# A change to a kernel

A Trainium2 kernel in raw Bass for eight cores. Each change is traced through the code before it is run; then its result is given, and at the end why.

## The kernel

This version passes the check below. Parts that the changes do not touch are left out, as marked.

~~~python
from contextlib import ExitStack
import numpy as np
import concourse.bass as bass
from concourse import mybir
F32 = mybir.dt.float32
F32R = mybir.dt.float32r
ALU = mybir.AluOpType
ACT = mybir.ActivationFunctionType
AX = mybir.AxisListType
B, T, D, R = 4, 1024, 128, 64
E, HF = 8, 256
NH, HD = 16, 8
ST = 4
MASK = -10000.0
FAR = -1.0e38
EPS = 1e-5
N_CORES = 8
HALVES = N_CORES // B
P = 128
OWN = T // HALVES
NO = OWN // P
NG = OWN // ST
NTL = NO + 1
TOK = NTL * P
# ... lines 25 to 33 left out
KW = 2 * NG + P
HG = 4
GH = NH // HG
# ... lines 37 to 43 stand in the diff
PACK1 = dict(wrep=2 * NH * 32, wv=D, wf=2 * D, dft=3 * D, cproj=D, bqk=2 * HG, bv=D)
def columns(pack):
    at, out = 0, {}
# ... lines 47 to 50 left out
class Chain:
    def __init__(self, eng, sem):
        self.eng, self.sem, self.n = eng, sem, 0
    def __call__(self, ins):
        self.n += 1
        ins.then_inc(self.sem, 1)
        self.eng.wait_ge(self.sem, self.n)
# ... lines 58 to 76 stand in the diff
GAP_STEPS = [("V", 0, 0), ("K", 1, 0), ("K", 1, 1), ("K", 2, 0)]
def late_steps():
# ... lines 79 to 106 stand in the diff
DVE_PIECE = PIECE[0, 2]
def fill_banks():
# ... lines 109 to 120 stand in the diff
class Walk:
    def run(self, do, steps):
        for step in steps:
            self.step = step
            do(self, *step)
    def fills(self):
        return FILL_OF[self.step]
    def misc(self):
        return FILLS[self.fills()][0]
    def of_bank(self):
        return FILLS[self.fills()][1]
    def piece(self):
        return PIECE[self.step[1:]]
def build(nc, a, out):
    with ExitStack() as ctx:
        def sb(name, shape, dt=F32):
            return ctx.enter_context(nc.sbuf_tensor(name, shape, dt))
        def sem(name):
            return ctx.enter_context(nc.semaphore(name))
        banks = ctx.enter_context(nc.psum_tensor("banks", [P, 8, 512], F32))
        bank = [banks[:, i, :] for i in range(8)]
# ... lines 142 to 146 left out
        e_ = {k: early[:, v] for k, v in early_at.items()}
        w = {k: pack0[:, v] for k, v in pack0_at.items()}
        w1 = {k: pack1[:, v] for k, v in pack1_at.items()}
        ident = e_["ident"]
# ... lines 151 to 155 left out
        xst, gsum = sb("xst", [P, NX, D]), sb("gsum", [P, 3, D])
        ones = sb("ones", [P, 512])
        xnT, z, zs = sb("xnT", [P, TOK]), sb("z", [P, TOK]), sb("zs", [P, TOK])
# ... lines 159 to 165 stand in the diff
        L, Lh, Ll = sb("L", [P, 6 * R]), sb("Lh", [P, 7 * R], F32R), sb("Ll", [P, 7 * R], F32R)
        zh, zl = sb("zh", [P, TOK], F32R), sb("zl", [P, TOK], F32R)
        woT, bb = sb("woT", [P, D]), sb("bb", [P, 2])
# ... lines 169 to 175 left out
        identr = sb("identr", [P, P], F32R)
# ... lines 177 to 179 left out
        wrep = w1["wrep"].rearrange("p (k h e) -> p k h e", k=2, h=NH)
        bqs, bl, lowq = sb("bqs", [P, HG]), sb("bl", [P, 2, HG]), sb("lowq", [P, 1])
        aT, G = sb("aT", [P, 2, D]), sb("G", [P, D])
# ... lines 183 to 216 stand in the diff
        scan_ready, z_ready = sem("scan_ready"), sem("z_ready")
        zh_ready, zl_ready, Ll_ready = sem("zh_ready"), sem("zl_ready"), sem("Ll_ready")
        set1_ps, set1_sb, set2_ps, set2_sb = sem("set1_ps"), sem("set1_sb"), sem("set2_ps"), sem("set2_sb")
        bb_ready, g_ps, g_sb = sem("bb_ready"), sem("g_ps"), sem("g_sb")
        lg_ps, dif_ready, tanh_ready, w9_ready = sem("lg_ps"), sem("dif_ready"), sem("tanh_ready"), sem("w9_ready")
        w9_ps, w9T_ready, lg_used = sem("w9_ps"), sem("w9T_ready"), sem("lg_used")
        r_ps, r_act, r_dve = sem("r_ps"), sem("r_act"), sem("r_dve")
        w1h_ready, w1l_ready, w1l1_ready = sem("w1h_ready"), sem("w1l_ready"), sem("w1l1_ready")
        h_ps, sil_ready, h_used = sem("h_ps"), sem("sil_ready"), sem("h_used")
        y_ps, y_used = sem("y_ps"), sem("y_used")
        xn2_ready, xn2_ps, xn2T_ready, xn2l_ready = sem("xn2_ready"), sem("xn2_ps"), sem("xn2T_ready"), sem("xn2l_ready")
# ... lines 228 to 235 stand in the diff
        oT_ready, f_ps, out_ready, out_done = sem("oT_ready"), sem("f_ps"), sem("out_ready"), sem("out_done")
        block = ctx.enter_context(nc.Block())
        cols = [slice(lo * P, hi * P) for lo, hi in CHUNKS]
# ... lines 239 to 241 left out
        def strided(lo, hi):
            return slice(TOK + lo // ST, TOK + min(hi, OWN) // ST)
        def every(lo, hi):
# ... lines 245 to 252 stand in the diff
        def pair(p):
            return slice(p * PW, (p + 1) * PW)
        def misc_full(eng, wk):
            eng.wait_ge(m_ps, wk.fills() + 1)
        @block.sync
        def _(sp):
            sp.dma_start(x[:, LN1[0], :], a["x"][:, LN1[0], :]).then_inc(x_in, 16)
            sp.dma_start(x[:, LN1[1], :], a["x"][:, LN1[1], :]).then_inc(xo_in, 16)
            for e in range(E):
                sp.dma_start(experts[:, e, :], a["experts"][e]).then_inc(expert_in[e], 16)
                if e == 1:
                    sp.dma_start(pack0[:, 0:B1], a["pack0"][:, 0:B1]).then_inc(pack0_in, 16)
# ... lines 265 to 290 stand in the diff
            sp.wait_ge(out_done, 2 * 16)
        @block.scalar
        def _(act):
# ... lines 294 to 313 left out
            def layer1(wk, kind, g, i):
                if kind == "K":
                    misc_full(act, wk)
                    side, lo, hi = PIECES[g][i]
                    piece, n = wk.piece(), hi - lo
                    if piece >= SLOTS:
                        act.wait_ge(*converted(piece - SLOTS))
                    act.wait_ge(identr_ready, 4)
                    o = bank[wk.misc()][:, 0:n]
                    if piece == DVE_PIECE:
                        pass
                    elif side == "Q":
                        S.activation(kt[piece % SLOTS][:, 0:n], o, ACT.Identity, scale=SCALE, bias=bqs[:, g:g + 1])
                    else:
                        S.activation(kt[piece % SLOTS][:, 0:n], o, ACT.Identity, bias=w1["bqk"][:, HG + g:HG + g + 1])
                    k = "QK".index(side)
                    S.activation(hp[piece % SLOTS][:, 0:n], o, ACT.Identity, scale=(lowq[:, :], e_["low"][:, 1:2])[k],
                                 bias=bl[:, k, g:g + 1]).then_inc(hp_ready if piece == DVE_PIECE else m_used[wk.misc()], 1)
                elif kind == "V":
                    misc_full(act, wk)
                    at = 0
                    act.wait_ge(twice_ready, 2)
                    for lo, hi in V_SLOTS[i]:
                        n = (hi - lo) * D
                        last = S.activation(vaug[:, lo:hi, :, 0:HD], bank[wk.misc()][:, at:at + n]
                                            .rearrange("p (j h e) -> p j h e", h=NH, e=HD), ACT.Identity,
# ... lines 340 to 363 stand in the diff
            xh_out(0)
            high(1)
            xT_out(0)
# ... lines 367 to 375 left out
            def others():
                act.wait_ge(ln_ready, 2)
                for t in range(NTL, NX):
                    S.activation(xst[:, t, :], x[:, t, :], ACT.Identity, scale=ln[:, 5, t:t + 1],
                                 bias=ln[:, 6, t:t + 1]).then_inc(xno_ready, 1)
# ... lines 381 to 401 left out
            for c in range(2):
                n = width[c]
                for e in range(E):
# ... lines 405 to 438 left out
                    if c == 0 and e == E - 1:
# ... lines 440 to 442 left out
                        S.activation(mloc_r[:, :], mloc[:, :], ACT.Copy).then_inc(identr_ready, 1)
                        S.activation(lowq[:, :], e_["low"][:, 0:1], ACT.Copy, scale=SCALE)
                        S.activation(bl[:, 1, :], w1["bqk"][:, HG:2 * HG], ACT.Identity, scale=e_["low"][:, 1:2])
                        S.activation(bqs[:, :], w1["bqk"][:, 0:HG], ACT.Copy, scale=SCALE).then_inc(identr_ready, 1)
                        act.wait_ge(identr_ready, 3)
# ... lines 448 to 457 stand in the diff
                        xn2T_out(0)
                        act.wait_ge(shift_ps, 1)
                        S.activation(shift[:, :], bank[7][:, 0:D], ACT.Copy).then_inc(shift_sb, 1)
# ... lines 461 to 465 left out
            S.activation(aT[:, :, :], bank[0][:, 0:2 * D].rearrange("p (k n) -> p k n", k=2), ACT.Copy,
                         scale=1.0 / D).then_inc(g_sb, 1)
# ... lines 468 to 474 left out
        def _(pool):
            G_ = nc.gpsimd
            link = Chain(pool, g_chain)
            link(G_.memset(power[:, :], -0.5))
# ... lines 479 to 485 stand in the diff
            def low(e):
                pool.wait_ge(w1h_ready, e + 1)
                G_.tensor_tensor(W1l[e], experts[:, e, 0:2 * HF], W1h[e].bitcast(F32),
                                 ALU.subtract).then_inc(w1l_ready, 1)
# ... lines 490 to 503 left out
            def z_low(c):
                pool.wait_ge(zh_ready, c + 1)
                G_.tensor_tensor(zl[:, cols[c]], z[:, cols[c]], zh[:, cols[c]].bitcast(F32), ALU.subtract).then_inc(zl_ready, 1)
            z_low(0)
            low(5)
            low(6)
            z_low(1)
# ... lines 511 to 524 stand in the diff
                                      base=0, pattern=[[1, P]], channel_multiplier=-1))
                for lo, other in ((0, 64), (64, 0)):
                    last = G_.memset(mloc[lo:lo + 64, other:other + 64], FAR)
                link(last)
# ... lines 529 to 539 stand in the diff
                pool.wait_ge(twice_ready, 2)
                link(G_.tensor_copy(vaug[:, 2:, :, HD], twice[:, 1:2].unsqueeze(2).broadcast_to([P, NO, NH])))
                pool.sem_inc(mask_ready, 1)
# ... lines 543 to 552 stand in the diff
                                      fill=MASK, base=0, pattern=[[0, NO], [-1, P]], channel_multiplier=1))
                for lo, other in ((0, 64), (64, 0)):
                    last = G_.memset(mask1[lo:lo + 64, :, 2 * NG + other:2 * NG + other + 64], FAR)
# ... lines 556 to 564 left out
            masks_global()
            masks_local()
# ... lines 567 to 586 stand in the diff
                    G_.tensor_tensor(x[:, 0:NO, :], x[:, 0:NO, :], shift[:, :].unsqueeze(1).broadcast_to([P, NO, D]),
                                     ALU.add).then_inc(shifted, 1)
# ... lines 589 to 601 stand in the diff
            link = Chain(dve, d_chain)
            V = nc.vector
# ... lines 604 to 773 left out
            def layer1(wk, kind, g, i):
                if kind == "K" and wk.piece() == DVE_PIECE:
# ... lines 776 to 791 stand in the diff
                    misc_full(dve, wk)
                    V.tensor_tensor(x[:, lo:hi, :], x[:, lo:hi, :],
                                    bank[wk.misc()][:, 0:(hi - lo) * D].rearrange("p (t d) -> p t d", d=D),
                                    ALU.add).then_inc(m_used[wk.misc()], 1)
                elif kind == "A":
                    tile, n = 2 * (g % PAIRS) + i // 2, 4 * g + i
# ... lines 798 to 810 stand in the diff
                    top4 = mx[:, g % 2, :, :]
                    hi, lo = nm[:, g % 2, :, :, KQ], nm[:, g % 2, :, :, KQ + 1]
                    dve.wait_ge(a_used, 2 * GH * (g + 1))
                    V.tensor_scalar(hi, top4, -1.0, None, ALU.mult).then_inc(n_hi, 1)
                    dve.wait_ge(n_hi, g + 1)
                    V.scalar_tensor_tensor(out=lo, in0=top4, scalar=-1.0, in1=hi.bitcast(F32),
                                           op0=ALU.mult, op1=ALU.subtract).then_inc(n_ready, 1)
# ... lines 818 to 831 stand in the diff
                    heads, p = g // PAIRS, g % PAIRS
# ... lines 833 to 845 stand in the diff
            link(statistics2(1, *CHUNKS[1]))
            variance(slice(*CHUNKS[1]))
# ... lines 848 to 852 left out
        def _(pe):
            def mm(o, l, r_, first=True, last=True, **k):
                return pe.matmul(o, l, r_, start=first, stop=last, **k)
# ... lines 856 to 928 left out
            def layer1(wk, kind, g, i):
# ... lines 930 to 937 left out
                if kind == "K":
                    side, lo, hi = PIECES[g][i]
# ... lines 940 to 947 left out
                elif kind == "V":
                    pe.wait_ge(xn2T_ready, i + 1)
                    rows = [xn2T[:, s] for s in tiles]
                    rows = rows[0:3] if i == 0 else [rows[3], xn2T[:, ST - 1:OWN:ST], xn2T[:, OWN:TOK]]
                    for k, row in enumerate(rows):
                        last = mm(o[:, tiles[k]], row, w1["wv"])
                    last.then_inc(m_ps, 1)
                    values.append((m_used[wk.misc()], wk.of_bank() + 1))
# ... lines 956 to 1037 stand in the diff
                        pe.wait_ge(g_sb, 2)
                    pe.wait_ge(xn2T_ready, i + 1)
                    for t in range(lo, hi):
# ... lines 1041 to 1047 stand in the diff
                    turned[g] = (m_used[wk.misc()], wk.of_bank() + 1)
                elif kind == "F":
# ... lines 1050 to 1062 stand in the diff
                for e in range(E):
                    hidden(c, e)
                    if c == 0 and e == 0:
# ... lines 1066 to 1111 left out
                    if e or c:
                        down(*((c, e - 1) if e else (0, E - 1)))
                    if c == 1 and e == 0:
# ... lines 1115 to 1122 stand in the diff
                        mm(bank[7][:, 0:D], bvT[:, :], w1["cproj"], False, True).then_inc(shift_ps, 1)
                    if c == 1 and e == LN2_AT:
                        transposes2(0)
# ... lines 1126 to 1148 left out
    own = 1.0 / (half * OWN + np.arange(1, OWN + 1))
    other = 1.0 / ((1 - half) * OWN + ST * np.arange(1, NG + 1))
# ... lines 1151 to 1166 left out
    sp = {n[7:]: v for n, v in a.items() if n.startswith("L1_ffn_")}
    def rows(v, n=1):
# ... lines 1169 to 1189 left out
    for core in range(N_CORES):
        b, half = divmod(core, HALVES)
        made = constants(half)
        own, other = (l0["x"][b, h * OWN:(h + 1) * OWN] for h in (half, 1 - half))
        other = other.reshape(NG, ST, D)
        tiles = np.concatenate([own.reshape(NO, P, D).transpose(1, 0, 2), other[:, ST - 1:], other[:, :ST - 1]], 1)
# ... lines 1196 to 1207 left out
    for core in range(N_CORES):
        b, half = divmod(core, HALVES)
        y[b, half * OWN:(half + 1) * OWN] = got.results[core]["out_dram"].transpose(1, 0, 2).reshape(OWN, D)
    return y
~~~

## The check

Each version is built for the chip and then run in the instruction-level simulator with its race detector on. The run must end, and the outputs must be finite and agree with the reference within bounds. A version can fail by a data race, a semaphore race, a deadlock, NaN or inf, wrong values, a read of memory that it has not written, or a refusal by the build. The simulator fills memory that was never written with NaN and refuses most reads of bytes that still belong to an earlier tile.

## Change 1, to the kernel above

~~~diff
--- before.py
+++ after.py
@@ -37,7 +37,9 @@
 KQ = 3 * HD
 KM = KQ + 2
 KC = TOK + NG
-PARTS = ("local", "own", "other")
+KO = 26
+KB = 28
+PARTS = ("own", "other", "local")
 EARLY = dict(ident=P, Wr=E, br=E, desc=E, flag=1, nflag=1, otherm=1, low=2)
 PACK0 = dict(Winv=D, WO=D, WQ=D, WK=D, vb=3 * R, wb=3 * R, ub=2 * R, ut=R, xt=R, bias_b=1, bias_t=1, al_bi=1,
              al_tri=1, al_rows=1, b1=2 * HF // P * E)
@@ -58,19 +60,17 @@
 PAIRS = NO // 2
 UNITS = HG * PAIRS
 PW = 2 * P
-SETS = 2 * len(PARTS)
 MID = CHUNKS[0][1] * P
 PIECES = [[("Q", 0, MID), ("K", 0, MID), ("K", MID, TOK), ("Q", MID, OWN)],
           [("Q", 0, MID), ("K", 0, MID), ("K", MID, TOK), ("Q", MID, OWN)],
          [("Q", 0, MID), ("K", 0, MID), ("K", MID, TOK), ("Q", MID, OWN)],
          [("K", 0, OWN), ("K", OWN, TOK), ("Q", 0, OWN)]]
-KZ = 3
-MISC = "VYKMTU"
+MISC = "VYKMU"
 MB = 6
 LEAD_MB = (6, 7, 6, 7, 4, 5, 6, 7, 4, 5, 4, 7, 5, 6, 4)
-AB = ((0, 1), (2, 3))
-SB = (4, 5)
-END_SB = (1, 3, 4, 5)
+AB = (0, 1, 2)
+SB = (3, 4, 5)
+FB = (0, 1)
 OB = 7
 V_SLOTS = (((2, 5),), ((5, 6), (0, 2)))
 EARLY_STEPS = [("K", 0, 0), ("K", 0, 1)]
@@ -79,28 +79,24 @@
     steps = [("K", 0, 2), ("V", 0, 1), ("A", 0, 0), ("A", 0, 1), ("K", 0, 3), ("A", 0, 2), ("K", 1, 2), ("A", 0, 3),
              ("K", 1, 3), ("N", 0, 0), ("A", 1, 0), ("K", 2, 1), ("Y", 0, 0), ("M", 0, 0), ("A", 1, 1), ("K", 2, 3)]
     ends = [("K", 2, 2), ("K", 3, 0), ("K", 3, 1), ("K", 3, 2), ("Y", 0, 1)]
-    for u in range(UNITS - 1):
+    for u in range(UNITS):
         more = u + 1 < UNITS
+        steps += [("G", u, 0)]
         steps += [("A", u + 1, 2)] * more
-        steps += [("S", u, 0)]
+        steps += [("G", u, 1)]
         steps += [("A", u + 1, 3)] * more
-        steps += [("S", u, 1)]
         if u:
             steps += [("P", u - 1, i) for i in range(len(PARTS))] + [("O", u - 1, 0)]
-        steps += [("S", u, 2)]
+        steps += [("B", u, 0), ("L", u, 0)]
         steps += [("N", u + 1, 0), ("M", u + 1, 0)] * more
-        steps += [("S", u, 3)]
         steps += [("T", u - 1, 0)] * (u > 0)
-        steps += [("S", u, 4)]
+        steps += [("B", u, 1), ("L", u, 1)]
         if u + 2 < UNITS:
-            steps += [("A", u + 2, 0), ("S", u, 5), ("A", u + 2, 1)]
-        else:
-            steps += [("S", u, 5)]
+            steps += [("A", u + 2, 0), ("A", u + 2, 1)]
         steps += ends[u:u + 1]
     u = UNITS - 1
-    return steps + [("S", u, 0), ("S", u, 1)] + [("P", u - 1, i) for i in range(len(PARTS))] + \
-        [("O", u - 1, 0), ("S", u, 2), ("S", u, 3), ("T", u - 1, 0), ("P", u, 0), ("S", u, 4), ("S", u, 5), ("P", u, 1),
-         ("U", 0, 0), ("P", u, 2), ("F", 0, 0), ("O", u, 0), ("T", u, 0), ("U", 1, 0), ("F", 1, 0)]
+    return steps + [("U", 0, 0), ("P", u, 0), ("P", u, 1), ("F", 0, 0), ("P", u, 2), ("O", u, 0), ("T", u, 0), ("U", 1, 0),
+                    ("F", 1, 0)]
 STEPS = late_steps()
 ALL_STEPS = EARLY_STEPS + GAP_STEPS + STEPS
 PIECE = {step[1:]: n for n, step in enumerate(s for s in ALL_STEPS if s[0] == "K")}
@@ -109,12 +105,10 @@
     steps = sum(kind in MISC for kind, _, _ in ALL_STEPS)
     order = LEAD_MB + (MB,) * (steps - len(LEAD_MB))
     return [(b, order[:n].count(b)) for n, b in enumerate(order)]
-def score_bank(n):
-    k = n - UNITS * SETS + 2 * len(END_SB)
-    if k < 0:
-        return SB[n % len(SB)], n - len(SB)
-    return END_SB[k % len(END_SB)], n - len(END_SB) if k >= len(END_SB) - len(SB) else None
+def score_fills():
+    return {step: 2 * k for k, step in enumerate(s for s in STEPS if s[0] in "GL")}
 FILLS = fill_banks()
+SCORES = score_fills()
 FILL_OF = {step: n for n, step in enumerate(s for s in ALL_STEPS if s[0] in MISC)}
 FILLS_OF = {b: sum(f[0] == b for f in FILLS) for b in (4, 5, 6, 7)}
 SLOTS = 4
@@ -159,7 +153,7 @@
         carry = sb("carry", [P, 2])
         xh, xl = sb("xh", [P, TOK], F32R), sb("xl", [P, TOK], F32R)
         W1s = sb("W1s", [P, 2 * E, 2 * HF], F32R)
-        KE = GH * KC // (2 * HF)
+        KE = 6
         W1h, W1l = ([W1s[:, (k * KE + e) if e < KE else 2 * KE + k * (E - KE) + e - KE, :] for e in range(E)]
                     for k in range(2))
         UB, UTb = sb("UB", [P, D]), sb("UTb", [R + E + 1, D])
@@ -183,34 +177,34 @@
         mask1 = sb("mask1", [P, NO, KW])
         mloc, mloc_r = sb("mloc", [P, P]), sb("mloc_r", [P, P], F32R)
         bvT, shift = sb("bvT", [P, P]), sb("shift", [P, D])
-        rank, pick, twice = sb("rank", [P, P]), sb("pick", [P, P]), sb("twice", [P, 2])
+        rank, pick, twice = sb("rank", [P, P + 1]), sb("pick", [P, 2, P]), sb("twice", [P, 2])
         vall = sb("vaug", [P, (2 + NO) * NH * (HD + 1) + 32 - HD - 1])
         vaug = vall[:, 0:(2 + NO) * NH * (HD + 1)].rearrange("p (t h e) -> p t h e", t=2 + NO, h=NH)
         kt23, hp01 = sb("kt", [P, 2, 512]), sb("hp", [P, 2, 512], F32R)
         kt = [xst[:, :, :].rearrange("p (u t) d -> p u (t d)", u=2)[:, u, :] for u in range(2)] + \
              [kt23[:, u, :] for u in range(2)]
         hp = [hp01[:, u, :] for u in range(2)] + [W1s[:, 2 * KE + u, :] for u in range(2)]
-        qs, ks, qm = sb("qs", [P, HG, OWN], F32R), sb("ks", [P, 2, KC], F32R), sb("qm", [P, 2, PW], F32R)
-        kz0 = sb("kz", [P, GH, KC], F32R)
-        kz12 = W1s[:, 0:2 * KE, :].rearrange("p e n -> p (e n)").rearrange("p (k r c) -> p k r c", k=2, r=GH)
-        kz = [kz0[:, :, :], kz12[:, 0, :, :], kz12[:, 1, :, :]]
+        qs, ks0, qm = sb("qs", [P, HG, OWN], F32R), sb("ks", [P, KC], F32R), sb("qm", [P, 2, PW], F32R)
+        W1f = W1s[:, :, :].rearrange("p e n -> p (e n)")
+        km = W1f[:, 0:HG * 2 * PW].rearrange("p (g k c) -> p g k c", g=HG, k=2)
+        ks = [ks0[:, :]] + [W1f[:, HG * 2 * PW + g * KC:HG * 2 * PW + (g + 1) * KC] for g in range(HG - 1)]
+        marks, om = sb("marks", [P, 2, PW]), sb("om", [P, 1])
         junk, mx = sb("junk", [P, GH, KW]), sb("mx", [P, 2, 2, GH])
         nm = sb("nm", [P, 2, 2, GH, 32], F32R)
         rd = sb("rd", [P, 2, 2 * GH])
         free = experts[:, :, :].rearrange("p e n -> p (e n)")
-        pT = free[:, 0:8 * 512].rearrange("p (u q) -> p u q", u=8)
-        onum = free[:, 8 * 512:9 * 512].rearrange("p (u q) -> p u q", u=2)
-        on = free[:, 9 * 512:10 * 512].rearrange("p (t d) -> p t d", t=NO)
-        oT = free[:, 10 * 512:11 * 512].rearrange("p (k q) -> p k q", k=PAIRS)
+        pT = free.rearrange("p (k c) -> p k c", k=2)
+        onum, on = sb("onum", [P, 2, PW]), sb("on", [P, NO, D])
+        oT = sb("oT", [P, PAIRS, PW])
         xo_in, xh_ready, xn2h_ready = sem("xo_in"), sem("xh_ready"), sem("xn2h_ready")
         x_in, early_in, pack0_in, pack1_in = sem("x_in"), sem("early_in"), sem("pack0_in"), sem("pack1_in")
         small_in, rcount_in, b1_in = sem("small_in"), sem("rcount_in"), sem("b1_in")
         expert_in = [sem(f"expert_in{e}") for e in range(E)]
         g_chain, d_chain = sem("g_chain"), sem("d_chain")
         g_const, mask_ready, warm_ready = sem("g_const"), sem("mask_ready"), sem("warm_ready")
-        rank_ready, rank_ps, rows_ready, kz_copied = sem("rank_ready"), sem("rank_ps"), sem("rows_ready"), sem("kz_copied")
+        rank_ready, rank_ps, rows_ready = sem("rank_ready"), sem("rank_ps"), sem("rows_ready")
         shift_ps, shift_sb, shifted = sem("shift_ps"), sem("shift_sb"), sem("shifted")
-        twice_ready, strided_ready = sem("twice_ready"), sem("strided_ready")
+        twice_ready, t_used = sem("twice_ready"), sem("t_used")
         var_ready, root_ready = sem("var_ready"), sem("root_ready")
         ln_ready, xn_ready, xno_ready, gsum_ready = sem("ln_ready"), sem("xn_ready"), sem("xno_ready"), sem("gsum_ready")
         xT_ps, gT_ps, xT_ready, xl_ready = sem("xT_ps"), sem("gT_ps"), sem("xT_ready"), sem("xl_ready")
@@ -228,8 +222,8 @@
         wreph_ready, wrepl_ready, identr_ready = sem("wreph_ready"), sem("wrepl_ready"), sem("identr_ready")
         m_ps, m_used = sem("m_ps"), {b: sem(f"m_used{b}") for b in FILLS_OF}
         hp_ready = sem("hp_ready")
-        qk_ready, k_rows, kz_clear = sem("qk_ready"), [sem(f"k_rows{g}") for g in range(HG)], sem("kz_clear")
-        k0_ready = sem("k0_ready")
+        qk_ready, km_ready, t_ps = sem("qk_ready"), sem("km_ready"), sem("t_ps")
+        k0_ready, om_ready = sem("k0_ready"), sem("om_ready")
         a_ps, a_used, n_hi, n_ready, qm_ready = sem("a_ps"), sem("a_used"), sem("n_hi"), sem("n_ready"), sem("qm_ready")
         v_ready, s_ps, p_ready, p_used = sem("v_ready"), sem("s_ps"), sem("p_ready"), sem("p_used")
         on_ready, rd_ready, on_done = sem("on_ready"), sem("rd_ready"), sem("on_done")
@@ -245,8 +239,10 @@
             return slice(ST - 1, min(hi, OWN) - lo, ST)
         def converted(piece):
             if piece == DVE_PIECE:
-                return k0_ready, GH
+                return k0_ready, 1
             return qk_ready, piece + (piece < DVE_PIECE)
+        def last_keys(g):
+            return max(PIECE[g, m] for m, v in enumerate(PIECES[g]) if v[0] == "K")
         def values_of(tile, h):
             lo = (tile * NH + h) * (HD + 1)
             return vall[:, lo:lo + 32]
@@ -265,26 +261,6 @@
                 if e == 3:
                     sp.dma_start(rcount[:, :], a["rcount"]).then_inc(rcount_in, 16)
             sp.dma_start(pack1[:, :], a["pack1"]).then_inc(pack1_in, 16)
-            def layer1(wk, kind, g, i):
-                if kind == "K" and wk.piece() == (PIECE[0, 1] if g == 0 else max(
-                        PIECE[g, m] for m, v in enumerate(PIECES[g]) if v[0] == "K")):
-                    sp.wait_ge(*converted(wk.piece()))
-                    if g >= KZ:
-                        sp.wait_ge(s_ps, (g - KZ + 1) * PAIRS * SETS)
-                    n = KC if g else PIECES[0][1][2]
-                    for r in range(GH):
-                        rows = slice(32 * r, 32 * r + KM)
-                        sp.dma_start(kz[g % KZ][rows, r, 0:n].bitcast(F32),
-                                     ks[rows, g % 2, 0:n].bitcast(F32)).then_inc(k_rows[g], 16)
-            wk = Walk()
-            sp.wait_ge(rows_ready, 1)
-            sp.wait_ge(h_ps, 2 * E + 2 * KE)
-            sp.dma_start(kz[1].bitcast(F32), kz0[:, :, :].bitcast(F32)).then_inc(kz_copied, 16)
-            sp.wait_ge(kz_copied, 16)
-            wk.run(layer1, EARLY_STEPS)
-            sp.dma_start(kz[2].bitcast(F32), kz[1].bitcast(F32)).then_inc(kz_copied, 16)
-            sp.wait_ge(kz_copied, 2 * 16)
-            wk.run(layer1, GAP_STEPS + STEPS)
             for i in range(2):
                 sp.wait_ge(out_ready, i + 1)
                 sp.dma_start(out[:, 2 * i:2 * i + 2, :], x[:, 2 * i:2 * i + 2, :]).then_inc(out_done, 16)
@@ -340,24 +316,23 @@
                                             scale=twice[:, 1:2] if lo else 1.0)
                         at += n
                     last.then_inc(m_used[wk.misc()], 1)
-                elif kind == "S":
-                    n = SETS * g + i
-                    act.wait_ge(s_ps, n + 1)
-                    if n >= 8:
-                        act.wait_ge(p_used, (n - 8) // 2 + 1)
-                    S.activation(pT[:, n % 8, :], bank[score_bank(n)[0]], ACT.Exp,
-                                 bias=e_["otherm"] if PARTS[i // 2] == "other" else 0.0).then_inc(p_ready, 1)
+                elif kind in "GL":
+                    for m in range(2):
+                        f, r = SCORES[wk.step] + m, 2 * i + m
+                        act.wait_ge(s_ps, f + 1)
+                        if g >= 2:
+                            act.wait_ge(p_used, len(PARTS) * (g - 1))
+                        n, at = (2 * PW, 2 * r * PW) if kind == "G" else (PW, (2 * GH + r) * PW)
+                        S.activation(pT[:, g % 2, at:at + n], bank[SB[f % 3]][:, 0:n], ACT.Exp).then_inc(p_ready, 1)
                 elif kind == "O":
                     act.wait_ge(p_used, len(PARTS) * (g + 1))
                     if g >= 2:
-                        act.wait_ge(*normalised[g - 2])
-                    S.activation(onum[:, g % 2, :], bank[OB][:, pair(g % PAIRS)], ACT.Copy).then_inc(on_ready, 1)
-                elif kind == "T":
-                    normalised[g] = (m_used[wk.misc()], wk.of_bank() + 1)
+                        act.wait_ge(t_used, g - 1)
+                    S.activation(onum[:, g % 2, :], bank[OB][:, 0:PW], ACT.Copy).then_inc(on_ready, 1)
                 elif kind == "U":
                     misc_full(act, wk)
                     S.activation(oT[:, g, :], bank[wk.misc()][:, 0:PW], ACT.Copy).then_inc(m_used[wk.misc()], 1)
-            normalised, wk = {}, Walk()
+            wk = Walk()
             act.wait_ge(g_chain, 1)
             S.activation(warm[:, :], power[:, 0:1], ACT.Silu)
             high(0)
@@ -448,10 +423,13 @@
                         S.activation(bl[:, 0, :], bqs[:, :], ACT.Identity, scale=e_["low"][:, 0:1]).then_inc(identr_ready, 1)
                     if c == 1 and e == 1:
                         act.wait_ge(rank_ps, 1)
-                        act.wait_ge(kz_clear, 1)
-                        for r in range(GH):
-                            S.activation(kz0[:, r, TOK:KC], bank[6][:, 0:P], ACT.Copy)
-                        S.activation(bvT[:, :], bank[6][:, P:2 * P], ACT.Copy).then_inc(rows_ready, 1)
+                        for k in range(2):
+                            S.activation(marks[:, k, NG:2 * NG], bank[6][:, k * PW:k * PW + NG], ACT.Copy)
+                        S.activation(om[:, :], bank[6][:, NG:NG + 1], ACT.Copy).then_inc(om_ready, 1)
+                        act.wait_ge(om_ready, 1)
+                        S.activation(marks[:, :, 0:NG], ones[:, 0:2 * NG].rearrange("p (k n) -> p k n", k=2), ACT.Copy,
+                                     scale=om[:, :])
+                        S.activation(bvT[:, :], bank[7][:, 0:P], ACT.Copy).then_inc(rows_ready, 1)
                     if c == 1 and e == LN2_AT:
                         xn2_out(0)
                     if c == 1 and e == LN2_AT + 1:
@@ -479,7 +457,6 @@
             G_.memset(qm[:, :, :].bitcast(F32), 0.0).then_inc(warm_ready, 1)
             G_.memset(ones[:, :], 1.0)
             G_.memset(w9[:, :, 0:1], 1.0).then_inc(g_const, 1)
-            G_.memset(kz0[:, :, :].bitcast(F32), 0.0).then_inc(kz_clear, 1)
             def root(t, turn):
                 pool.wait_ge(var_ready, turn)
                 G_.tensor_tensor(ln[:, 2, t], ln[:, 1, t], power[:, t], ALU.pow).then_inc(root_ready, 1)
@@ -511,14 +488,17 @@
             low(7)
             def masks_transposed():
                 G_.memset(rank[:, :], 0.0)
-                G_.memset(pick[:, :], 0.0)
+                G_.memset(pick[:, :, :], 0.0)
                 link(G_.memset(mloc[:, :], 0.0))
                 pool.wait_ge(early_in, 16)
-                G_.tensor_copy(pick[:, 28:28 + NO], ident[:, 0:NO])
-                G_.tensor_copy(pick[:, 60:60 + NO], ident[:, NO:2 * NO])
-                link(G_.affine_select(out=rank[:, :], in_=rank[:, :], compare_op=ALU.is_ge, fill=MASK,
+                for k in range(2):
+                    rows = pick[:, k, :].rearrange("p (r e) -> p r e", r=GH)
+                    G_.tensor_copy(rows[:, :, KB:], ident[:, k * NO:(k + 1) * NO].unsqueeze(1).broadcast_to([P, GH, NO]))
+                    G_.tensor_copy(rows[:, :, KO], ident[:, 2 * NO:2 * NO + 1].broadcast_to([P, GH]))
+                G_.tensor_tensor(rank[:, P:], ident[:, 2 * NO:2 * NO + 1], e_["otherm"], ALU.mult)
+                link(G_.affine_select(out=rank[:, 0:P], in_=rank[:, 0:P], compare_op=ALU.is_ge, fill=MASK,
                                       base=0, pattern=[[-1, 2 * NO], [0, NG // (2 * NO)]], channel_multiplier=1))
-                link(G_.affine_select(out=rank[:, :], in_=rank[:, :], compare_op=ALU.not_equal, fill=FAR,
+                link(G_.affine_select(out=rank[:, 0:P], in_=rank[:, 0:P], compare_op=ALU.not_equal, fill=FAR,
                                       base=0, pattern=[[-1, 2 * NO], [0, NG // (2 * NO)]], channel_multiplier=1))
                 pool.sem_inc(rank_ready, 1)
                 link(G_.affine_select(out=mloc[:, :], in_=mloc[:, :], compare_op=ALU.is_ge, fill=MASK,
@@ -529,11 +509,10 @@
                 pool.sem_inc(mask_ready, 1)
             def clear():
                 link(G_.memset(nm[:, :, :, :, :].bitcast(F32), 0.0))
+                link(G_.memset(nm[:, :, :, :, KO].rearrange("p k t r -> p (k t) r").bitcast(F32), 1.0))
                 for half in range(2):
-                    for k in range(PAIRS):
-                        for t in range(2):
-                            block = 28 + 2 * t + half
-                            last = G_.memset(nm[64 * half:64 * half + 64, k, t, k, block:block + 1].bitcast(F32), 1.0)
+                    for t in range(2):
+                        last = G_.memset(nm[64 * half:64 * half + 64, :, t, :, KB + 2 * t + half].bitcast(F32), 1.0)
                     link(last)
                 G_.memset(vall[:, (2 + NO) * NH * (HD + 1):], 0.0)
                 G_.memset(vaug[:, 0:2, :, HD:HD + 1], 1.0)
@@ -543,10 +522,10 @@
             def masks_clear():
                 link(G_.memset(mask1[:, :, :], 0.0))
             def masks_global():
-                G_.affine_select(out=mask1[:, :, 0:NG], in_=mask1[:, :, 0:NG], compare_op=ALU.is_ge, fill=MASK,
+                G_.affine_select(out=mask1[:, :, NG:2 * NG], in_=mask1[:, :, NG:2 * NG], compare_op=ALU.is_ge, fill=MASK,
                                  base=-(ST - 1), pattern=[[P, NO], [-ST, NG]], channel_multiplier=1)
                 pool.wait_ge(early_in, 16)
-                G_.tensor_tensor(mask1[:, :, NG:2 * NG], ones[:, 0:NO * NG].rearrange("p (t k) -> p t k", t=NO),
+                G_.tensor_tensor(mask1[:, :, 0:NG], ones[:, 0:NO * NG].rearrange("p (t k) -> p t k", t=NO),
                                  e_["otherm"].unsqueeze(2).broadcast_to([P, NO, NG]), ALU.mult)
             def masks_local():
                 link(G_.affine_select(out=mask1[:, :, 2 * NG:KW], in_=mask1[:, :, 2 * NG:KW], compare_op=ALU.is_ge,
@@ -567,20 +546,25 @@
             weights_low()
             root(slice(*CHUNKS[0]), 3)
             def layer1(wk, kind, g, i):
-                if kind == "K" and wk.piece() != DVE_PIECE:
+                if kind == "K":
                     side, lo, hi = PIECES[g][i]
                     piece, n = wk.piece(), hi - lo
-                    halves = kt[piece % SLOTS][:, 0:n], hp[piece % SLOTS][:, 0:n]
-                    pool.wait_ge(m_used[wk.misc()], wk.of_bank() + 1)
-                    if g >= 2 and side == "K":
-                        pool.wait_ge(k_rows[g - 2], 16 * GH)
-                    dst = qs[:, g, lo:hi] if side == "Q" else ks[:, g % 2, lo:hi]
-                    if side == "K" and lo < OWN:
-                        at = every(lo, hi)
-                        if g:
-                            G_.tensor_tensor(ks[:, g % 2, strided(lo, hi)], halves[0][:, at], halves[1][:, at].bitcast(F32),
+                    if piece == DVE_PIECE:
+                        pool.wait_ge(k0_ready, 1)
+                    else:
+                        halves = kt[piece % SLOTS][:, 0:n], hp[piece % SLOTS][:, 0:n]
+                        pool.wait_ge(m_used[wk.misc()], wk.of_bank() + 1)
+                        if side == "K" and lo < OWN:
+                            at = every(lo, hi)
+                            G_.tensor_tensor(ks[g][:, strided(lo, hi)], halves[0][:, at], halves[1][:, at].bitcast(F32),
                                              ALU.subtract)
-                    G_.tensor_tensor(dst, halves[0], halves[1].bitcast(F32), ALU.subtract).then_inc(qk_ready, 1)
+                        dst = qs[:, g, lo:hi] if side == "Q" else ks[g][:, lo:hi]
+                        G_.tensor_tensor(dst, halves[0], halves[1].bitcast(F32), ALU.subtract).then_inc(qk_ready, 1)
+                    if piece == last_keys(g):
+                        pool.wait_ge(*converted(piece))
+                        pool.wait_ge(rows_ready, 1)
+                        G_.tensor_tensor(km[:, g, :, :], ks[g][:, OWN:KC].bitcast(F32).unsqueeze(1).broadcast_to([P, 2, PW]),
+                                         marks[:, :, :], ALU.add).then_inc(km_ready, 1)
                 elif kind == "Y" and i == 1:
                     pool.wait_ge(shift_sb, 1)
                     pool.wait_ge(m_used[wk.misc()], wk.of_bank() + 1)
@@ -589,13 +573,6 @@
             wk = Walk()
             wk.run(layer1, EARLY_STEPS)
             root(slice(*CHUNKS[1]), 4)
-            side, lo, hi = PIECES[0][1]
-            pool.wait_ge(qk_ready, 2)
-            pool.wait_ge(kz_copied, 16)
-            for r in range(GH):
-                rows = slice(32 * r, 32 * r + KM)
-                G_.tensor_copy(kz0[rows, r, strided(lo, hi)], ks[rows, 0, every(lo, hi)]).then_inc(strided_ready, 1)
-                pool.wait_ge(strided_ready, r + 1)
             wk.run(layer1, GAP_STEPS + STEPS)
         @block.vector
         def _(dve):
@@ -776,16 +753,12 @@
                     side, lo, hi = PIECES[g][i]
                     n = hi - lo
                     dve.wait_ge(hp_ready, 1)
-                    dve.wait_ge(kz_copied, 16)
-                    for r in range(GH):
-                        rows = slice(32 * r, 32 * r + KM)
-                        for dst, at in ((strided(lo, hi), every(lo, hi)), (slice(lo, hi), slice(0, n))):
-                            last = V.scalar_tensor_tensor(out=kz[0][rows, r, dst], in0=bank[wk.misc()][rows, at],
-                                                          scalar=w1["bqk"][rows, HG + g:HG + g + 1],
-                                                          in1=hp[DVE_PIECE % SLOTS][rows, at].bitcast(F32),
-                                                          op0=ALU.add, op1=ALU.subtract)
-                        last.then_inc(k0_ready, 1)
-                    dve.wait_ge(k0_ready, GH)
+                    o, part = bank[wk.misc()][:, 0:n], hp[DVE_PIECE % SLOTS][:, 0:n].bitcast(F32)
+                    for dst, at in ((slice(lo, hi), slice(0, n)), (strided(lo, hi), every(lo, hi))):
+                        last = V.scalar_tensor_tensor(out=ks[g][:, dst], in0=o[:, at], scalar=w1["bqk"][:, HG + g:HG + g + 1],
+                                                      in1=part[:, at], op0=ALU.add, op1=ALU.subtract)
+                    last.then_inc(k0_ready, 1)
+                    dve.wait_ge(k0_ready, 1)
                     dve.sem_inc(m_used[wk.misc()], 1)
                 elif kind == "Y":
                     lo, hi = CHUNKS[0] if i == 0 else (CHUNKS[1][0], NO)
@@ -798,13 +771,9 @@
                     if n == 0:
                         dve.wait_ge(mask_ready, 3)
                     dve.wait_ge(a_ps, n + 1)
-                    lo = AB[n % 2][0]
-                    scores = banks[:, lo:lo + 2, :].rearrange("p b n -> p (b n)")[:, 0:3 * PW].rearrange("p (k n) -> p k n", k=3)
                     for m in range(2):
                         r = 2 * (i % 2) + m
-                        V.tensor_tensor_reduce(junk[:, 2 * (n % 2) + m, :].rearrange("p (k n) -> p k n", k=3),
-                                               scores[:, :, m * P:(m + 1) * P],
-                                               mask1[:, tile, :].rearrange("p (k n) -> p k n", k=3),
+                        V.tensor_tensor_reduce(junk[:, 2 * (n % 2) + m, :], bank[AB[(2 * n + m) % 3]][:, 0:KW], mask1[:, tile, :],
                                                1.0, -3.0e38, ALU.add, ALU.max,
                                                mx[:, g % 2, i // 2, r:r + 1]).then_inc(a_used, 1)
                 elif kind == "N":
@@ -818,14 +787,14 @@
                 elif kind == "M":
                     misc_full(dve, wk)
                     if g >= 2:
-                        dve.wait_ge(s_ps, SETS * (g - 1))
+                        dve.wait_ge(s_ps, SCORES["L", g - 2, 1] + 2)
                     V.tensor_tensor(qm[:, g % 2, :], bank[wk.misc()][:, 0:PW],
                                     qs[:, g // PAIRS, pair(g % PAIRS)].bitcast(F32), ALU.add).then_inc(qm_ready, 1)
                     dve.wait_ge(qm_ready, g + 1)
                     dve.sem_inc(m_used[wk.misc()], 1)
                 elif kind == "T":
-                    misc_full(dve, wk)
-                    sums = bank[wk.misc()][:, 0:PW].rearrange("p (t r e) -> p t r e", t=2, r=GH)
+                    dve.wait_ge(t_ps, g + 1)
+                    sums = bank[OB][:, PW:2 * PW].rearrange("p (t r e) -> p t r e", t=2, r=GH)
                     inv = rd[:, g % 2, :].rearrange("p (t r e) -> p t r e", t=2, e=1)
                     V.reciprocal(inv, sums[:, :, :, HD:HD + 1]).then_inc(rd_ready, 1)
                     dve.wait_ge(rd_ready, g + 1)
@@ -833,13 +802,13 @@
                     V.tensor_tensor(on[:, 2 * p:2 * p + 2, heads * GH * HD:(heads + 1) * GH * HD]
                                     .rearrange("p t (r e) -> p t r e", r=GH),
                                     sums[:, :, :, 0:HD], inv.broadcast_to([P, 2, GH, HD]),
-                                    ALU.mult).then_inc(m_used[wk.misc()], 1)
+                                    ALU.mult).then_inc(t_used, 1)
                 elif kind == "F":
                     tiles = slice(2 * g, 2 * g + 2)
                     dve.wait_ge(f_ps, g + 1)
                     dve.wait_ge(shifted, 1)
                     V.tensor_tensor(x[:, tiles, :], x[:, tiles, :],
-                                    bank[AB[g][0]][:, 0:PW].rearrange("p (t d) -> p t d", d=D),
+                                    bank[FB[g]][:, 0:PW].rearrange("p (t d) -> p t d", d=D),
                                     ALU.add).then_inc(out_ready, 1)
             wk = Walk()
             wk.run(layer1, EARLY_STEPS)
@@ -956,82 +925,88 @@
                 elif kind == "A":
                     n = 4 * g + i
                     if n % (4 * PAIRS) == 0:
-                        pe.wait_ge(k_rows[heads], 16 * GH)
+                        for m, (side, lo, hi) in enumerate(PIECES[heads]):
+                            if side == "K":
+                                pe.wait_ge(*converted(PIECE[heads, m]))
                     tile = 2 * p + i // 2
                     for m, (side, lo, hi) in enumerate(PIECES[heads]):
                         if i % 2 == 0 and side == "Q" and lo <= tile * P < hi:
                             pe.wait_ge(*converted(PIECE[heads, m]))
                     if n == 0:
                         pe.wait_ge(g_sb, 2)
-                    if n < 2:
-                        pe.wait_ge(k0_ready, 2 * n + 2)
-                        pe.wait_ge(strided_ready, 2 * n + 2)
-                    if n >= 2:
-                        pe.wait_ge(a_used, 2 * (n - 1))
-                    two = slice(2 * (i % 2), 2 * (i % 2) + 2)
-                    q, k = qs[:, heads, tiles[2 * p + i // 2]], kz[heads % KZ]
-                    first, second = (bank[b].rearrange("p (k r n) -> p k r n", k=2, r=2) for b in AB[n % 2])
-                    mm(first[:, 0, :, :], q, k[:, two, TOK:KC], True, False, skip_group_check=True)
-                    mm(first[:, 1, :, :], q, k[:, two, OWN:TOK], False, True, skip_group_check=True)
-                    mm(second[:, 0, :, :], q, k[:, two, tiles[2 * p + i // 2]]).then_inc(a_ps, 1)
+                    if n:
+                        pe.wait_ge(a_used, 2 * n - 1)
+                    for k, (keys, at) in enumerate(((slice(OWN, KC), slice(0, 2 * NG)), (tiles[tile], slice(2 * NG, KW)))):
+                        for m in range(2):
+                            r = 2 * (i % 2) + m
+                            rows = slice(32 * r, 32 * r + 32)
+                            last = mm(bank[AB[(2 * n + m) % 3]][:, at], qs[rows, heads, tiles[tile]], ks[heads][rows, keys],
+                                      k == 0, k == 1, skip_group_check=True)
+                    last.then_inc(a_ps, 1)
                 elif kind == "M":
                     pe.wait_ge(n_ready, g + 1)
                     for t in range(2):
                         last = mm(o[:, tiles[t]], nm[:, g % 2, t, :, :].rearrange("p r e -> p (r e)"), identr[:, :])
                     last.then_inc(m_ps, 1)
-                elif kind == "S":
-                    n = SETS * g + i
-                    part, two = PARTS[i // 2], (2 * (i % 2), 2 * (i % 2) + 1)
-                    if i == 0:
+                elif kind in "GB":
+                    f = SCORES["G" if kind == "G" else "L", g, i]
+                    if f == 0:
+                        pe.wait_ge(xn2T_ready, 2)
+                        for b in SB[1:]:
+                            pe.wait_ge(m_used[b], FILLS_OF[b])
+                    else:
+                        pe.wait_ge(p_ready, f - 1)
+                    two = [bank[SB[(f + m) % 3]] for m in range(2)]
+                    if kind == "B":
+                        for m in range(2):
+                            mm(two[m][:, 0:PW].rearrange("p (t k) -> p t k", t=2), identr[:, :],
+                               mloc_r[:, :].unsqueeze(1).broadcast_to([P, 2, P]), True, False, skip_group_check=True)
+                    else:
                         pe.wait_ge(qm_ready, g + 1)
-                    b, before = score_bank(n)
-                    if n < len(SB):
-                        pe.wait_ge(m_used[b], FILLS_OF[b])
-                    elif before is None:
-                        pe.wait_ge(a_used, 2 * GH * UNITS)
-                    else:
-                        pe.wait_ge(p_ready, before + 1)
-                    o, q, k = bank[b], qm[:, g % 2, :], kz[heads % KZ]
-                    if part == "local":
-                        for m, r in enumerate(two):
-                            for t in range(2):
-                                mm(o[:, tiles[2 * m + t]], k[:, r, tiles[2 * p + t]], q[:, tiles[t]], m + t == 0, False,
-                                   skip_group_check=True)
-                        last = mm(o.rearrange("p (t k) -> p t k", k=P), identr[:, :],
-                                  mloc_r[:, :].unsqueeze(1).broadcast_to([P, 4, P]), False, True,
-                                  skip_group_check=True)
-                    else:
-                        keys = slice(TOK, KC) if part == "own" else slice(OWN, TOK)
-                        for m, r in enumerate(two):
-                            last = mm(o[:, pair(m)], k[:, r, keys], q, m == 0, True, skip_group_check=True)
-                    last.then_inc(s_ps, 1)
+                        pe.wait_ge(km_ready, heads + 1)
+                        for k in (1, 0):
+                            for m in range(2):
+                                rows = slice(32 * (2 * i + m), 32 * (2 * i + m) + 32)
+                                last = mm(two[m][:, (1 - k) * PW:(2 - k) * PW], km[rows, heads, p, k * NG:(k + 1) * NG],
+                                          qm[rows, g % 2, :], k == 1, k == 0, skip_group_check=True)
+                                if k == 0:
+                                    last.then_inc(s_ps, 1)
+                elif kind == "L":
+                    f = SCORES[wk.step]
+                    for t in range(2):
+                        for m in range(2):
+                            rows = slice(32 * (2 * i + m), 32 * (2 * i + m) + 32)
+                            last = mm(bank[SB[(f + m) % 3]][:, tiles[t]], ks[heads][rows, tiles[2 * p + t]],
+                                      qm[rows, g % 2, tiles[t]], False, t == 1, skip_group_check=True)
+                            if t == 1:
+                                last.then_inc(s_ps, 1)
                 elif kind == "P":
-                    n = len(PARTS) * g + i
-                    pe.wait_ge(p_ready, 2 * n + 2)
-                    if n == 0:
+                    local = PARTS[i] == "local"
+                    pe.wait_ge(p_ready, SCORES["L" if local else "G", g, 1] + 2)
+                    if g == 0 and i == 0:
                         pe.wait_ge(m_used[OB], FILLS_OF[OB])
                         for v in values:
                             pe.wait_ge(*v)
                     if i == 0 and g:
                         pe.wait_ge(on_ready, g)
-                    local = PARTS[i] == "local"
+                        pe.wait_ge(t_used, g)
                     for t in range(2 if local else 1):
                         for r in range(GH):
-                            rows, h, at = slice(32 * r, 32 * r + 32), GH * heads + r, (r % 2) * PW
-                            probs = pT[:, (2 * n + r // 2) % 8, :]
+                            rows, h = slice(32 * r, 32 * r + 32), GH * heads + r
                             if local:
-                                last = mm(bank[OB][rows, tiles[2 * p + t]], values_of(2 + 2 * p + t, h),
-                                          probs[:, at + t * P:at + (t + 1) * P], t == 0, False, skip_group_check=True)
+                                at = (2 * GH + r) * PW + t * P
+                                last = mm(bank[OB][rows, tiles[t]], values_of(2 + 2 * p + t, h),
+                                          pT[:, g % 2, at:at + P], False, t == 1, skip_group_check=True)
                             else:
-                                last = mm(bank[OB][rows, pair(p)], values_of(("own", "other").index(PARTS[i]), h),
-                                          probs[:, at:at + PW], False, PARTS[i] == "other", skip_group_check=True)
+                                at = (2 * r + i) * PW
+                                last = mm(bank[OB][rows, 0:PW], values_of(i, h), pT[:, g % 2, at:at + PW], i == 0, False,
+                                          skip_group_check=True)
                     last.then_inc(p_used, 1)
                 elif kind == "T":
                     pe.wait_ge(on_ready, g + 1)
                     for t in range(2):
-                        last = pe.transpose(o[:, tiles[t]], onum[:, g % 2, tiles[t]], ident)
-                    last.then_inc(m_ps, 1)
-                    normalised[g] = (m_used[wk.misc()], wk.of_bank() + 1)
+                        last = pe.transpose(bank[OB][:, PW + t * P:PW + (t + 1) * P], onum[:, g % 2, tiles[t]], ident)
+                    last.then_inc(t_ps, 1)
                 elif kind == "Y":
                     lo, hi = CHUNKS[0] if i == 0 else (CHUNKS[1][0], NO)
                     if i == 0:
@@ -1041,7 +1016,7 @@
                         last = mm(o[:, tiles[t - lo]], xn2T[:, tiles[t]], G[:, :])
                     last.then_inc(m_ps, 1)
                 elif kind == "U":
-                    pe.wait_ge(*normalised[UNITS - PAIRS + g])
+                    pe.wait_ge(t_used, UNITS - PAIRS + g + 1)
                     for t in range(2):
                         last = pe.transpose(o[:, tiles[t]], on[:, 2 * g + t, :], ident)
                     last.then_inc(m_ps, 1)
@@ -1050,13 +1025,13 @@
                     pe.wait_ge(*turned[g])
                     pe.wait_ge(a_used, 2 * GH * UNITS)
                     for t in range(2):
-                        last = mm(bank[AB[g][0]][:, tiles[t]], oT[:, g, tiles[t]], w1["cproj"])
+                        last = mm(bank[FB[g]][:, tiles[t]], oT[:, g, tiles[t]], w1["cproj"])
                     last.then_inc(f_ps, 1)
             def project(o, at, high, low):
                 mm(o, Lh[:, at:at + 2 * R], high, True, False)
                 mm(o, Ll[:, at:at + 2 * R], high, False, False)
                 mm(o, Lh[:, at:at + 2 * R], low, False, True).then_inc(r_ps, 1)
-            values, normalised, turned, wk = [], {}, {}, Walk()
+            values, turned, wk = [], {}, Walk()
             for c, (lo, hi) in enumerate(CHUNKS):
                 n, xc, zc = width[c], (xh[:, cols[c]], xl[:, cols[c]]), (zh[:, cols[c]], zl[:, cols[c]])
                 pe.wait_ge(xh_ready, c + 1)
@@ -1115,8 +1090,10 @@
                         pe.wait_ge(pack1_in, 16)
                         pe.wait_ge(rank_ready, 1)
                         pe.wait_ge(w9T_ready, 1)
-                        mm(bank[6][:, 0:P], pick[:, :], rank[:, :])
-                        pe.transpose(bank[6][:, P:2 * P], w1["bv"], ident).then_inc(rank_ps, 1)
+                        pe.wait_ge(r_dve, 4)
+                        mm(bank[6][:, 0:P + 1], pick[:, 0, :], rank[:, :])
+                        mm(bank[6][:, PW:PW + P], pick[:, 1, :], rank[:, 0:P])
+                        pe.transpose(bank[7][:, 0:P], w1["bv"], ident).then_inc(rank_ps, 1)
                     if c == 1 and e == LN2_AT:
                         pe.wait_ge(r_dve, 8)
                         mm(bank[7][:, 0:D], ones[0:2, 0:P], bias2[:, 0:D], True, False)
~~~

### Trace

1. Hunks in order.
- Constants: KO=26 and KB=28 are new. PARTS is reordered to own, other, local.
- SETS and KZ go. MISC loses T, AB=(0,1,2), SB=(3,4,5), FB=(0,1).
- Steps: S becomes G, B and L. `score_fills` replaces `score_bank`.
- Buffers: kz goes. ks0, km and ks[1..3] (the last two inside W1s), marks and om come in. onum, on and oT get their own space. pT spans all of experts.
- Semaphores: km_ready, t_ps, t_used and om_ready come. kz_copied, k_rows, kz_clear and strided_ready go.
- Sync loses its key copies. Act, Pool, DVE and PE are rewritten to match. bvT moves through bank 7.

2. Sizes. OWN=512, NG=128, TOK=640, KC=768, KW=384, PW=256, UNITS=8. kz0 frees 12288 B and ks frees 3072 B per partition. marks, pick, onum, on and oT add about 8.7 KB, so space shrinks. W1f has 8192 columns: km takes 0:2048 and ks[1..3] take 2048:4352. hp[2] and hp[3] sit in rows 12 and 13, columns 6144 up, so nothing overlaps. The largest pT column is (8+3)*256+256 = 3072 per half. That needs 6144 expert columns; the experts width is declared in a left-out line.

3. Could km or ks[1] overwrite expert weights that PE still reads, now that `sp.wait_ge(h_ps, 2 * E + 2 * KE)` is gone? Columns 0:4352 are W1s rows 0 to 8, which hold experts 0 to 5. The first writer is Pool at ("K",1,1), piece 3. It waits `m_used`, which Act raises after m_ps. Piece 2, one step earlier, already writes hp[2], the row of W1h[6], so this point must lie after hidden(1,6). PE matmuls complete in program order, as the Trainium skill's TensorE page says. km[0] comes later still, at piece 5. The `m_used` chain closes this.

4. Piece numbering: K00=0, K01=1, K10=2, K11=3, K20=4, K02=5, so DVE_PIECE=5. `converted` gives qk_ready piece+1 below 5 and piece above it; Pool skips the increment at 5, so the counts agree. k0_ready is now raised once and waited at 1.

5. Is every key column written? For groups 0 to 2 the pieces are 0:MID and MID:TOK. Taking MID=384 (CHUNKS is left out), the strided parts are 640:736 and 736:768. Group 3 writes 640:768 from its first piece; its second has lo=OWN and skips the branch. For piece 5, DVE writes both parts, taking one PSUM tensor and one SBUF tensor, which the PSUM page allows. km reads OWN:KC after `pool.wait_ge(*converted(piece))` and marks after rows_ready. All are filled.

6. Masks. rank row j holds MASK where the block exceeds j and FAR where they are equal. pick half k takes rows 4k..4k+3 into KB..KB+3, and nm sets KB+2t+half to 1, so j=4p+2t+half is right. Row 8 of rank is 0 in columns 0:128 and otherm in column 128; pick sends it to KO, and nm[KO]=1. marks is `om` on other keys and rank on own keys, matching km's k=0 and k=1. The local product needs rows 26..31 of ks to be zero; these come from wrep and bqk, whose host lines are left out. The nm bitcasts are strided, a form already used for `hi.bitcast(F32)`.

7. A steps. Fill 2n+m goes to bank (2n+m)%3. n=0: banks 0,1. n=1: banks 2,0, waits a_used 1, so fill 0 has been read. n=2: banks 1,2, waits 3. n=31 waits 61; its fills 62 and 63 follow fills 59 and 60. Each bank receives only one row tile r at a time, so the row-tile collision on the PSUM page does not arise. The second matmul has start False on cleared columns and overwrites them. mask1 now puts other before own, matching OWN:KC.

8. Score fills. Unit u has f=8u, 8u+2 for G and 8u+4, 8u+6 for L. Fill f waits p_ready f-1, which covers fill f-2; f-3 is earlier. At f=2: banks 5,3, wait 1, fill 0 read. At f=62: wait 61. G raises s_ps twice (k==0) and L twice (t==1); B raises none. Act waits f+1, so counts agree. For the first use, banks 4 and 5 wait their last misc fill, and K23 is fill 14, before G(0,0). Bank 3 waits xn2T_ready 2 and qm_ready 1; its older users lie in left-out lines.

9. B starts each bank with mloc over 0:PW using the full array, and L then adds with start False. In G, k=1 starts the bank and k=0 overwrites cleared bits at PW:2PW. P reads (2r+i)*PW, own first, as stored.

10. Reuse of pT and qm. Act for g>=2 waits p_used 3(g-1), covering unit g-2. M(g) waits s_ps SCORES["L",g-2,1]+2; for g=2 that is 8, all of unit 0.

11. Does T in bank 7 destroy sums? T writes PW:2PW after on_ready g+1, when O has copied 0:PW. P(g+1,0) then waits on_ready g+1 and t_used g+1, so DVE has finished reading. The transpose clears bits only after the group is complete, and P's own part starts each quadrant again. onum reuse waits t_used g-1. These waits order PE, Act and DVE on the bank.

12. Circular wait? Unit u: PE does G(u), P(u-1), then B/L, where f=8u+4 waits p_ready 8u+3, served by Act's G exps. Act then does O(u-1), needing p_used 3u, and L. PE's T follows L(u,0) and needs only O. The end runs U0 (t_used 7, T6 done), P7, O7, T7, U1 (t_used 8), F. A(4,0) at u=2 needs K22 from u=0; A(6,0) at u=4 needs K31 from u=2 and K32 from u=3. No cycle appears.

13. The new bank 7 use: PE waits `r_dve` 4, transposes bv to bank 7, and Act reads it before rows_ready. The next printed writer is the bias product at LN2_AT after r_dve 8. Could PE write bank 7 between these while Act reads? Any chunk 1 residual product there is in left-out lines, and so is its order against Act. The bvT read at LN2_AT already relies on Act having passed that point. This stays open, with no printed line showing a clash. Bank 6 columns 0:129 and 256:384 are disjoint, and om takes column 128.

14. Forecast. Every printed count, bank rotation and mask index traced agrees. The riskiest new accesses are the bvT read in bank 7, which only unseen lines could fault, and the ks writes over W1s, closed by the `m_used` wait. A bank 7 race is the leading alternative; wrong values from nonzero padding rows come next. The version is expected to pass.

Verdict before the run: it passes the check (chance of passing: 69 in 100).

### Result

The version passed the check.

## Why change 1 passed

A near version failed with a data race:

~~~text
PsumBankConflict: PSUM bank conflict (core 0): PE WRITE(banks) and the earlier DVE READ(banks) both use PSUM bank 7, partitions 0-31, and nothing orders them: the earlier instruction is DVE instruction #334 and engine PE is only synchronized with DVE instructions through #332.
Prior Instruction I-1228 : DVE TensorTensor wait:S[rd_ready]>=6 out=[dt.float32@on_set+320:[[512, 128], [128, 2], [1, 32]]] in=[dt.float32@banks_set+3840:[[4096, 128], [32, 8], [1, 8]], dt.float32@rd_set+8:[[16, 128], [1, 8], [0, 8]]] op=AluOpType.mult  update:S[t_used]++1
[cut]
~~~

From that version to this one:

~~~diff
--- before.py
+++ after.py
@@ -990,6 +990,5 @@
                     if i == 0 and g:
                         pe.wait_ge(on_ready, g)
-                    if i == 0 and g >= 2:
-                        pe.wait_ge(t_used, g - 1)
+                        pe.wait_ge(t_used, g)
                     for t in range(2 if local else 1):
                         for r in range(GH):
~~~

Transposes and output sums now share bank 7. P writes `bank[OB][rows, 0:PW]` and T reads `bank[OB][:, PW:2 * PW]`. The columns are disjoint, but the message and the Trainium skill's PSUM page both treat bank and quadrant, not address, as the conflict unit. So every P must follow the DVE read of the previous T. `pe.wait_ge(t_used, g)` with `if i == 0 and g` gives that: t_used reaches g once T(g-1)'s multiply is done.

The near version waited `g - 1`. Its message shows `rd_ready` >= 6, which is T(5), reading offset 3840 = 7*512 + 256. The PE write is not named; in the code the first PE write to bank 7 after T(5)'s transposes is P(6,0), which then waited only for t_used 5, T(4).

Earlier units were covered by accident. Before P(5,0), for example, A(7,2) waits a_used 59, meaning A(7,1)'s first reduction, which DVE does after T(4). At u=7 no A step remains, and G(7,0)'s qm_ready 8 comes from M(7), ahead of T(5) on DVE. For P(7,0), U(0,0) waits t_used 7.

The other orders hold by count: scores wait p_ready f-1, A steps wait a_used 2n-1.

The trace in hindsight. The forecast was right. Step 11 decided it: it traces T's read in bank 7 against the next P and closes it with t_used g+1. Step 14 then named other accesses as riskiest, not this one.

Step 12 is false in "P7, O7, T7, U1 (t_used 8), F": F(0,0) stands between P(7,1) and P(7,2), and only F(1,0) follows U1. No cycle follows, since PE's F(0,0) waits only for `turned[0]` and a_used 64.

Step 3's "must lie after hidden(1,6)", step 5's MID=384, step 6's zero padding rows and step 13's bank 7 order rest on left-out lines. The pass says only that the simulator found no fault through them; a chip was not run.

To carry over. When a change puts a second engine's reads into a PSUM bank that TensorE keeps writing, check that the writer waits for the latest read, in every trip including the last, where waits of other steps that happened to cover it have run out.
